# A change to a kernel

A Trainium2 kernel in raw Bass. Each change is traced through the code before it is run; then its result is given, and at the end why.

## The inputs

From the reference program:

~~~python
kernel_name = 'mk_lm_tower_d1_tok_ids512_r4_0ba816'
~~~

The reference program's inputs, by name, type and shape:

~~~text
x: int32 [8, 1024]
L0_tok_w: float32 [50257, 128]
L0_attn_Wq: float32 [128, 128]
L0_attn_Wk: float32 [128, 128]
L0_attn_Wv: float32 [128, 128]
L0_attn_Wo: float32 [128, 128]
L0_ffn_gate_w: float32 [64, 128]
L0_ffn_w1: float32 [64, 128, 64]
L0_ffn_w3: float32 [64, 128, 64]
L0_ffn_w2: float32 [64, 64, 128]
L0_ffn_sw1: float32 [128, 128]
L0_ffn_sw3: float32 [128, 128]
L0_ffn_sw2: float32 [128, 128]
~~~

## The kernel

This version passes the check below. Parts that the changes do not touch are left out, as marked.

~~~python
from contextlib import ExitStack
import concourse.bass as bass
from concourse import mybir
F32, BF16, I32, U32 = mybir.dt.float32, mybir.dt.bfloat16, mybir.dt.int32, mybir.dt.uint32
ALU = mybir.AluOpType
ACT = mybir.ActivationFunctionType
AX = mybir.AxisListType
P = 128
HEADS, HD = 8, 16
PAIRS = HEADS // 2
W = 64
EPS = 1e-5
SCALE = HD ** -0.5
NEG = -1e30
# ... lines 15 to 21 stand in the diff
    TILES = BATCH * SEQ // P
    SEQ_TILES = SEQ // P
    LOOPS = TILES // DEPTH - HEAD_ROUNDS
    EPAIRS = E // 2
    SLOTS = E * CAP
    VW = 2 * HD + 1
    assert D == P and SEQ_TILES % 8 == 0 and 2 * H == P and E == W
# ... lines 29 to 32 left out
    with ctx:
        def sb(name, shape, dt=F32):
            return ctx.enter_context(nc.sbuf_tensor(name, shape, dt))
        def sem(name):
            return ctx.enter_context(nc.semaphore(name))
# ... lines 38 to 40 left out
        before = sb("before", [P, P], BF16)
        count = sb("count", [P, E], BF16)
        onesb = sb("onesb", [P, P], BF16)
        masks = sb("masks", [P, 3 * P], BF16)
# ... lines 45 to 52 stand in the diff
        raw_gate = sb("raw_gate", [E, P])
        WqT, WkT, WvT, WoT = (sb(n, [P, P]) for n in ("WqT", "WkT", "WvT", "WoT"))
        gateT = sb("gateT", [P, E])
        shared13 = sb("shared13", [P, 2, P])
        shared2 = sb("shared2", [P, P])
        ids_i = sb("ids_i", [TILES, P], I32)
        ids_f = sb("ids_f", [TILES, P])
        idsT = sb("idsT", [P, TILES])
        hres = sb("hres", [P, TILES * P])
        x2T_all = sb("x2T_all", [P, TILES * P])
        slot_all = sb("slot_all", [P, 2 * TILES], I32)
# ... lines 64 to 70 stand in the diff
        QT = sb("QT", [P, 2, 2, 2, W])
        V = sb("V", [P, DEPTH, 2, PAIRS * VW])
        mx, nmx = sb("mx", [P, 2, PAIRS, 2]), sb("nmx", [P, 2, PAIRS, 2])
        prob = sb("prob", [P, 2, 2, PAIRS * P])
        probT = sb("probT", [P, 2, PAIRS * P])
# ... lines 76 to 85 stand in the diff
        pick = sb("pick", [P, 2, 2, E], BF16)
        tsum, trec = sb("tsum", [P, 1]), sb("trec", [P, 1])
        rank = sb("rank", [P, 2, E])
        pos, over, slotf = sb("pos", [P, 2]), sb("over", [P, 2]), sb("slotf", [P, 2])
        slot = sb("slot", [P, DEPTH, 2], I32)
        xs = sb("xs", [P, DEPTH, 4 * P])
# ... lines 92 to 101 stand in the diff
        ysel = sb("ysel", [P, 2 * DEPTH, 2, P])
        slot_next = sb("slot_next", [P, 2, 2 * DEPTH], I32)
# ... lines 104 to 110 stand in the diff
        def S(pair):
            return ps[:, pair, 0:2 * P]
        def PT(blk):
            return ps[:, 4 + blk, :]
        p_v = ps[:, 4, 0:2 * P]
        p_xT, p_mix = ps[:, 6, 0:P], ps[:, 6, P:3 * P]
        p_fold, p_x2T = ps[:, 6, P:2 * P], ps[:, 6, 2 * P:3 * P]
        p_q, p_k, p_log = ps[:, 6, 0:P], ps[:, 6, P:2 * P], ps[:, 6, 2 * P:2 * P + E]
        p_wo, p_rank = ps[:, 7, 0:P], ps[:, 7, P:P + E]
        p_o = ps[:, 7, 0:2 * PAIRS * VW]
        consts_ready = sem("consts_ready")
        pool_setup = sem("pool_setup")
        dve_setup = sem("dve_setup")
        weights_in = sem("weights_in")
        ids_in = sem("ids_in")
        shared_in = sem("shared_in")
        setup_T = sem("setup_T")
# ... lines 128 to 135 stand in the diff
        s_done, max_done, max_ready = sem("s_done"), sem("max_done"), sem("max_ready")
        p_ready, pT_done, pT_ready = sem("p_ready"), sem("pT_done"), sem("pT_ready")
# ... lines 138 to 145 stand in the diff
        scattered = [sem(f"scattered{r}") for r in range(DEPTH)]
# ... lines 147 to 165 stand in the diff
        def place(i, u, k):
            s = DEPTH * HEAD_ROUNDS + u - k
            return DEPTH * i + s, i + s // DEPTH, s % DEPTH
        def live(t):
            return not isinstance(t, int) or 0 <= t < TILES
        def past(t, lag):
            return not isinstance(t, int) or t >= lag
        def rounds(eng, step):
            for i in range(-HEAD_ROUNDS, 0):
                for u in range(DEPTH):
                    step(i, u)
            with eng.Fori(0, LOOPS) as i:
                for u in range(DEPTH):
                    step(i, u)
            for i in range(LOOPS, LOOPS + TAIL_ROUNDS):
                for u in range(DEPTH):
                    step(i, u)
        def tile_cols(t, n=P):
            return bass.ds(t * n, n)
        def pair_rounds(eng, step, depth):
            for u in range(DEPTH):
                step(0, u)
            with eng.Fori(1, EPAIRS // DEPTH) as i:
                for u in range(DEPTH):
                    step(i, u)
            for u in range(depth - 1):
                step(EPAIRS // DEPTH, u)
# ... lines 193 to 198 left out
        def _(sp):
            for n, w in enumerate((Wq, Wk, Wv, Wo)):
                sp.dma_start(raw[:, n, :], w).then_inc(weights_in, 16)
            sp.dma_start(raw_gate[:, :], gate_w).then_inc(weights_in, 16)
            sp.dma_start(ids_i[:, :], x.rearrange("b (n p) -> (b n) p", p=P)).then_inc(ids_in, 16)
            sp.wait_ge(consts_ready, 1)
            rows = P * 1024 // D
            for n in range(N_ZERO):
                sp.dma_start(xslots[n * rows:(n + 1) * rows, :].rearrange("(p a) d -> p (a d)", p=P),
                             zeros[:, :]).then_inc(zeroed, 16)
            sp.dma_start(yslots[SLOTS:SLOTS + 1, :], zeros[0:1, 0:D]).then_inc(zeroed, 16)
            sp.dma_start(shared13[:, 0, :], sw1).then_inc(shared_in, 16)
            sp.dma_start(shared13[:, 1, :], sw3).then_inc(shared_in, 16)
            sp.dma_start(shared2[:, :], sw2).then_inc(shared_in, 16)
            def load_weights(j, r):
                sp.dma_start(w13[:, r, :, 0, :], w1[bass.ds(j * 2, 2)].rearrange("e d h -> d e h")).then_inc(w_in[r], 16)
                sp.dma_start(w13[:, r, :, 1, :], w3[bass.ds(j * 2, 2)].rearrange("e d h -> d e h")).then_inc(w_in[r], 16)
                sp.dma_start(w2s[:, r, :], w2[bass.ds(j * 2, 2)].rearrange("e h d -> (e h) d")).then_inc(w_in[r], 16)
            def load_slots(j, r):
                sp.dma_start(xs[:, r, :].rearrange("p (e f) -> p e f", e=2),
                             xslots[bass.ds(j * (2 * CAP), 2 * CAP), :].rearrange("(e p i) d -> p e (i d)", e=2, i=2)
# ... lines 220 to 225 stand in the diff
                load_slots(r, r)
            def store_y(j, r):
                sp.wait_ge(y_ready, 2 * (j + 1))
                sp.dma_start(yslots[bass.ds(j * (2 * CAP), 2 * CAP), :].rearrange("(e p i) d -> p e (i d)", e=2, i=2),
                             ys[:, r, :].rearrange("p (e f) -> p e f", e=2)).then_inc(y_out[r], 16)
            def refill(j, r):
                if not isinstance(j, int) or j + DEPTH < EPAIRS:
                    sp.wait_ge(xsT_done, j + 1)
                    load_slots(j + DEPTH, r)
                if not isinstance(j, int) or 2 <= j < EPAIRS - 2:
                    sp.wait_ge(y_done, j - 1)
# ... lines 237 to 241 left out
            with sp.Fori(1, EPAIRS // DEPTH - 1) as i:
# ... lines 243 to 248 left out
            with sp.Fori(0, TILES // (2 * DEPTH)) as g:
                for b in range(2):
                    sp.wait_ge(comb, CREDIT + COMB_STEPS * (2 * g + b + 1))
                    sp.dma_start(out_rows[bass.ds((2 * g + b) * (DEPTH * P), DEPTH * P), :].rearrange("(n p) d -> p n d", p=P),
                                 acc[b].rearrange("p (n d) -> p n d", d=D)).then_inc(stored[b], 16)
            for b in range(2):
                sp.wait_ge(stored[b], CREDIT + 16 * (TILES // (2 * DEPTH)))
            sp.wait_ge(zeroed, 16 * (N_ZERO + 1))
        @block.gpsimd
        def _(pool):
# ... lines 259 to 281 left out
            link(pool.iota(expert_noi[:, :], pattern=[[1, E]], base=0, channel_multiplier=0))
            link(pool.memset(neghalf[:, :], -0.5))
            link(pool.memset(epscol[:, :], EPS))
            link(pool.memset(zero_i[:, :], 0))
# ... lines 286 to 329 stand in the diff
                                            in_offset=bass.IndirectOffsetOnAxis(ap=row_id[:, r:r + 1], axis=0)
                                            ).then_inc(gathered[r], 16)
                t, q, r = place(i, u, SCATTER)
                if live(t):
                    for k in range(2):
                        pool.indirect_dma_start(out=xslots[:, :],
                                                out_offset=bass.IndirectOffsetOnAxis(ap=slot[:, r, k:k + 1], axis=0),
                                                in_=x2[:, r, :], in_offset=None, bounds_check=SLOTS - 1,
                                                oob_is_err=False).then_inc(scattered[r], 16)
            rounds(pool, step)
            for r in range(DEPTH):
                pool.wait_ge(y_out[r], CREDIT + 16 * (EPAIRS // DEPTH))
            with pool.Fori(0, TILES // (2 * DEPTH)) as g:
                for b in range(2):
                    pool.wait_ge(slots_now, 2 * g + b + 1)
# ... lines 345 to 351 stand in the diff
                            pool.indirect_dma_start(
                                out=ysel[:, m, k, :], out_offset=None, in_=yslots[:, :],
# ... lines 354 to 356 left out
        def _(pe):
            pe.wait_ge(pool_setup, N_POOL_SETUP)
            pe.wait_ge(weights_in, 16 * N_WEIGHTS)
            for n in range(3):
                pe.transpose(ps[:, 0, n * P:(n + 1) * P], raw[:, n, :], ident[:, :])
            pe.transpose(ps[:, 2, 0:E], raw_gate[:, :], ident[0:E, 0:E]).then_inc(setup_T, 1)
            pe.wait_ge(dve_setup, 2)
            pe.transpose(ps[:, 1, 0:P], wo_perm[:, :], ident[:, :])
            pe.transpose(ps[:, 3, 0:TILES], ids_f[:, :], ident[0:TILES, 0:TILES]).then_inc(setup_T, 1)
            pe.wait_ge(dve_setup, N_DVE_SETUP)
            def score(i, u, pairs):
                t, q, r = place(i, u, SCORE)
                if not live(t):
                    return
                pe.wait_ge(qk_ready, t + 1)
                if past(t, 1):
                    pe.wait_ge(p_ready, PAIRS * (t - 1) + pairs[-1] + 1)
                c = P
                if r == 0:
                    start = (t % SEQ_TILES == 0) if isinstance(t, int) else (i & 1)
                    c = P - start * P
                for pair in pairs:
                    pe.matmul(S(pair), identb[:, :], masks[:, bass.ds(c, 2 * P)], start=True, stop=False)
                for blk in range(2):
                    for pair in pairs:
                        rows = slice(32 * pair, 32 * pair + 32)
                        c0 = (r % 2) * P + blk * W
                        mm = pe.matmul(S(pair)[:, blk * P:(blk + 1) * P],
                                       QT[rows, r % 2, blk, :, :].rearrange("p a q -> p (a q)"), KT[rows, c0:c0 + P],
                                       start=False, stop=(blk == 1))
                        if blk == 1:
                            mm.then_inc(s_done, 1)
# ... lines 389 to 393 left out
            def step(i, u):
                c, _, cr = place(i, u, PROJ)
                e, _, er = place(i, u, VALUE)
                f, _, fr = place(i, u, OUTP)
                g, _, gr = place(i, u, GATE)
                h, _, hr = place(i, u, ROUTE)
# ... lines 400 to 409 left out
                if live(c):
                    pe.wait_ge(xn_ready, c + 1)
                    pe.transpose(p_xT, xn[:, cr % 2, :], ident[:, :]).then_inc(xT_done, 1)
                if live(g):
                    pe.wait_ge(x2_ready, g + 1)
                    pe.transpose(p_x2T, x2[:, gr, :], ident[:, :]).then_inc(x2T_done, 1)
                if live(e):
                    pe.wait_ge(p_ready, PAIRS * (e + 1))
                    if past(e, 1):
# ... lines 419 to 422 left out
                score(i, u, (0, 1))
                if live(e):
                    if past(e, 1):
# ... lines 426 to 429 left out
                if live(f) or live(g):
                    pe.wait_ge(mix_ready, f + 1)
                if live(c):
                    cur = xnT[:, W + (cr % 2) * P:W + (cr % 2) * P + P]
                    pe.matmul(p_q, WqT[:, :], cur, start=True, stop=True)
# ... lines 435 to 441 stand in the diff
                    if past(f, 1):
                        pe.wait_ge(res_ready, f)
                    pe.matmul(p_wo, mixT[:, fr % 2, 0, :], WoT[:, :], start=True, stop=True).then_inc(wo_done, 1)
                if live(h):
                    pe.wait_ge(picking, PICK_STEPS * h + PICKED)
                    pe.wait_ge(counted, 2 * h)
                    if past(h, 1):
                        pe.wait_ge(rank_read, h)
                    pe.matmul(p_rank, onesb[:, :], count[:, :], start=True, stop=False)
                    pe.matmul(p_rank, before[:, :], pick[:, hr % 2, 0, :], start=False, stop=False)
                    pe.matmul(p_rank, before[:, :], pick[:, hr % 2, 1, :], start=False, stop=True).then_inc(rank_done, 1)
                if live(c):
                    if live(e):
                        pe.wait_ge(pT_ready, 2 * e + 1)
                    if past(c, 1):
                        pe.wait_ge(v_ready, c)
                    for blk in range(2):
# ... lines 459 to 464 stand in the diff
                    if live(h):
                        pe.wait_ge(rank_read, h + 1)
# ... lines 467 to 474 left out
            rounds(pe, step)
            pe.wait_ge(attn_ready, 2 * TILES)
            def pair_step(i, u):
                j, q, r = pair_place(i, u, 0)
                if pair_live(j):
                    pe.wait_ge(xs_in[r], 16 * (q + 1))
                    if past(j, 2):
                        pe.wait_ge(xsT_ready, j - 1)
                    for s in range(4):
                        mm = pe.transpose(ps[:, r % 2, s * P:(s + 1) * P], xs[:, r, s * P:(s + 1) * P], ident[:, :])
                    mm.then_inc(xsT_done, 1)
                j, q, r = pair_place(i, u, 1)
                if pair_live(j):
# ... lines 488 to 501 stand in the diff
                        mm = pe.transpose(ps[:, 4, n * P:(n + 1) * P],
                                          hid[:, r % 2, n, :, :].rearrange("p e h -> p (e h)"), ident[:, :])
                    mm.then_inc(hidT_done, 1)
                j, q, r = pair_place(i, u, 3)
                if pair_live(j):
                    pe.wait_ge(hidT_ready, j + 1)
                    if past(j, 1):
                        pe.wait_ge(y_ready, 2 * j)
                    for n in range(2):
                        for e in range(2):
                            rows = slice(e * H, (e + 1) * H)
                            c = (r % 2) * 2 * P + n * P
                            mm = pe.matmul(ps[:, 5 + e, c:c + P], hidT[rows, r % 2, n * P:(n + 1) * P],
                                           w2s[rows, r, :], start=True, stop=True)
# ... lines 516 to 530 stand in the diff
                                       start=True, stop=True)
                    mm.then_inc(sh2_done, 1)
        @block.vector
        def _(dve):
# ... lines 535 to 545 left out
            for n, wT in enumerate((WqT, WkT, WvT)):
                link(dve.tensor_copy(wT[:, :], ps[:, 0, n * P:(n + 1) * P]))
            link(dve.tensor_copy(gateT[:, :], ps[:, 2, 0:E]))
            dve.wait_ge(setup_T, 2)
            dve.tensor_copy(idsT[:, :], ps[:, 3, 0:TILES])
            link(dve.tensor_copy(WoT[:, :], ps[:, 1, 0:P]))
# ... lines 552 to 554 left out
            link(dve.tensor_tensor(fold2[:, :], ident[:, 0:W], ident[:, W:2 * W], ALU.add))
            view = ident[:, :].rearrange("p (g c) -> p g c", c=2 * HD)
            for a in range(2):
                link(dve.tensor_reduce(rowmask[:, a:a + 1], view[:, :, a * HD:(a + 1) * HD], AX.XY, ALU.add))
# ... lines 559 to 561 left out
            link(dve.memset(idx[:, :, :], 0.0))
            assert done[0] == N_DVE_SETUP
            def row_max(i, u, pair):
                t, q, r = place(i, u, SCORE)
                if live(t):
                    n = PAIRS * t + pair
                    dve.wait_ge(s_done, n + 1)
                    dve.tensor_reduce(mx[:, r % 2, pair, :], S(pair).rearrange("p (b k) -> p b k", b=2), AX.X,
                                      ALU.max).then_inc(max_done, 1)
                    dve.wait_ge(max_done, n + 1)
                    if past(t, 2):
                        dve.wait_ge(p_ready, n - 2 * PAIRS + 1)
                    dve.tensor_scalar(nmx[:, r % 2, pair, :], mx[:, r % 2, pair, :], -SCALE, None,
                                      ALU.mult).then_inc(max_ready, 1)
            def step(i, u):
                gt, gq, gr = place(i, u, GATHER)
                at, aq, ar = place(i, u, NORM1)
# ... lines 579 to 619 stand in the diff
                                      idx[:, b, :].unsqueeze(2).to_broadcast([P, 2, E]), ALU.is_equal).then_inc(picking, 1)
                row_max(i, u, 0)
# ... lines 622 to 660 stand in the diff
                    o = p_o.rearrange("p (b g c) -> p b g c", b=2, c=VW)
                    rr = rsum[:, r % 2, :].rearrange("p (b g) -> p b g", b=2)
                    dve.reciprocal(rr, o[:, :, :, 2 * HD]).then_inc(rsum_ready, 1)
                    dve.wait_ge(rsum_ready, t + 1)
                    if past(t, 2):
                        dve.wait_ge(fold_done, t - 1)
                    for a in range(2):
                        rows = slice(a * W, (a + 1) * W)
                        dve.tensor_tensor(
                            attn[rows, r % 2, :, a * W:(a + 1) * W].rearrange("p b (g d) -> p b g d", d=HD),
                            o[rows, :, :, a * HD:(a + 1) * HD],
                            rr[rows].unsqueeze(3).to_broadcast([W, 2, PAIRS, HD]), ALU.mult).then_inc(attn_ready, 1)
                t, q, r = place(i, u, ROUTE)
                if live(t):
                    n = RANK_STEPS * t
                    b = r % 2
                    dve.wait_ge(rank_read, t + 1)
                    dve.tensor_reduce(pos[:, :], rank[:, :, :], AX.X, ALU.add).then_inc(ranking, 1)
                    dve.wait_ge(ranking, n + 1)
                    dve.tensor_scalar(over[:, :], pos[:, :], float(CAP), float(2 * SLOTS), ALU.is_ge, ALU.mult)
                    dve.scalar_tensor_tensor(slotf[:, :], idx[:, b, :], float(CAP), pos[:, :], ALU.mult,
                                             ALU.add).then_inc(ranking, 1)
# ... lines 683 to 690 stand in the diff
            rounds(dve, step)
            for s in y_out:
                dve.engine_nop().then_inc(s, CREDIT)
# ... lines 694 to 715 stand in the diff
                    if past(j, DEPTH):
                        dve.wait_ge(y_out[r], CREDIT + 16 * q)
                    dve.tensor_copy(ys[:, r, 0:2 * P], ps[:, 5, (r % 2) * 2 * P:(r % 2 + 1) * 2 * P]).then_inc(y_ready, 1)
# ... lines 719 to 739 stand in the diff
                        m = b * DEPTH + n
                        a = acc[b][:, n * P:(n + 1) * P]
                        t = gg * DEPTH + n
                        c = COMB_STEPS * gg + 3 * n
                        dve.tensor_tensor(a, ps[:, 2, n * P:(n + 1) * P], hres[:, tile_cols(t)], ALU.add).then_inc(comb, 1)
                        dve.wait_ge(y_got[m], 32 * (g + 1))
                        for k in range(2):
                            dve.wait_ge(comb, CREDIT + c + k + 1)
                            ins = dve.scalar_tensor_tensor(a, ysel[:, m, k, :], gain_all[:, bass.ds(2 * t + k, 1)], a,
                                                           ALU.mult, ALU.add).then_inc(comb, 1)
                    dve.wait_ge(comb, CREDIT + COMB_STEPS * (gg + 1))
                    dve.wait_ge(slots_taken, gg + 1)
                    nxt = (gg + 2) & (TILES // DEPTH - 1)
# ... lines 753 to 755 left out
        def _(act):
            act.wait_ge(dve_setup, N_DVE_SETUP)
            def exps(i, u, pair):
                t, q, r = place(i, u, SCORE)
                if live(t):
                    act.wait_ge(max_ready, PAIRS * t + pair + 1)
                    if past(t, 2) and pair == 0:
                        act.wait_ge(pT_done, 2 * (t - 1))
                    for blk in range(2):
                        ins = act.activation(prob[:, r % 2, blk, pair * P:(pair + 1) * P],
                                             S(pair)[:, blk * P:(blk + 1) * P], ACT.Exp,
                                             bias=nmx[:, r % 2, pair, blk:blk + 1], scale=SCALE)
                    ins.then_inc(p_ready, 1)
            def copy_pT(i, u, blk):
                t, q, r = place(i, u, VALUE)
                if live(t):
                    act.wait_ge(pT_done, 2 * t + blk + 1)
                    if past(t, 1):
                        act.wait_ge(o_done, 2 * t + blk - 1)
                    act.copy(probT[:, blk, :], PT(blk)).then_inc(pT_ready, 1)
# ... lines 776 to 782 stand in the diff
                        act.wait_ge(v_done, c)
                        act.wait_ge(qk_done, c)
                if live(f):
                    act.wait_ge(fold_done, f + 1)
                    if past(f, 2):
                        act.wait_ge(wo_done, f - 1)
                if live(g):
# ... lines 790 to 796 stand in the diff
                    act.copy(xnT[:, W + (cr % 2) * P:W + (cr % 2 + 1) * P], p_xT).then_inc(xT_ready, 1)
                if live(f) or live(g):
                    lo, hi = (0 if live(f) else 1), (2 if live(g) else 1)
                    act.copy(mixT[:, fr % 2, lo:hi, :], p_mix.rearrange("p (n c) -> p n c", n=2)[:, lo:hi, :]
                             ).then_inc(mix_ready, 1)
# ... lines 802 to 805 left out
                if live(g):
                    act.wait_ge(log_done, g + 1)
                    if past(g, 2):
                        act.wait_ge(picking, PICK_STEPS * (g - 1))
                if live(c):
                    act.wait_ge(qk_done, c + 1)
                    if past(c, 1):
                        act.wait_ge(s_done, PAIRS * c)
                    for a in range(2):
                        act.activation(QT[:, cr % 2, :, a, :], p_q.rearrange("p (b q) -> p b q", b=2), ACT.Identity,
                                       scale=rowmask[:, a:a + 1])
# ... lines 817 to 819 left out
                if live(g):
                    act.activation(elog[:, gr % 2, :], p_log, ACT.Exp, scale=-1.0).then_inc(elog_ready, 1)
                exps(i, u, 2)
                exps(i, u, 3)
                if live(c):
                    act.wait_ge(v_done, c + 1)
                    if past(c, DEPTH):
# ... lines 827 to 829 left out
            rounds(act, step)
            def pair_step(i, u):
                j, q, r = pair_place(i, u, 0)
                if pair_live(j):
                    act.wait_ge(xsT_done, j + 1)
                    if past(j, 2):
                        act.wait_ge(up_done, j - 1)
                    act.copy(xsT[:, r % 2, :], ps[:, r % 2, :]).then_inc(xsT_ready, 1)
# ... lines 838 to 847 stand in the diff
                    if past(j, 2):
                        act.wait_ge(y_done, j - 1)
                    act.copy(hidT[:, r % 2, :], ps[:, 4, 0:2 * P]).then_inc(hidT_ready, 1)
                j, q, r = pair_place(i, u, 3)
                if pair_live(j):
                    act.wait_ge(y_done, j + 1)
                    if past(j, DEPTH):
                        act.wait_ge(y_out[r], CREDIT + 16 * q)
                    act.copy(ys[:, r, 2 * P:4 * P], ps[:, 6, (r % 2) * 2 * P:(r % 2 + 1) * 2 * P]).then_inc(y_ready, 1)
            pair_rounds(act, pair_step, 4)
            act.wait_ge(y_ready, 2 * EPAIRS)
# ... lines 859 to 866 stand in the diff
def kernel(**inputs):
# ... lines 868 to 883 left out
~~~

## The check

Each version is built for the chip and then run in the instruction-level simulator with its race detector on. The run must end, and the outputs must be finite and agree with the reference within bounds. A version can fail by a data race, a semaphore race, a deadlock, NaN or inf, wrong values, a read of memory that it has not written, or a refusal by the build. The simulator fills memory that was never written with NaN and refuses most reads of bytes that still belong to an earlier tile.

## Change 1, to the kernel above

~~~diff
--- before.py
+++ after.py
@@ -15,7 +15,7 @@
 CAP, ROUTE_SCALE = 256, 2.5
 DEPTH = 4
 HEAD_ROUNDS, TAIL_ROUNDS = 3, 3
-GATHER, NORM1, PROJ, SCORE, VALUE, OUTP, NORM2, GATE, ROUTE, SCATTER = range(10)
+GATHER, NORM1, PROJ, SCORE, VALUE, _, OUTP, NORM2, GATE, ROUTE, SCATTER = range(11)
 def lm_tower(nc, x, tok_w, Wq, Wk, Wv, Wo, gate_w, w1, w3, w2, sw1, sw3, sw2, out):
     BATCH, SEQ = x.shape
     E, D, H = w1.shape
@@ -45,8 +45,8 @@
         rowmask = sb("rowmask", [P, 2])
         expert_no = sb("expert_no", [P, E])
         expert_noi = sb("expert_noi", [P, E], I32)
-        neghalf = sb("neghalf", [P, 1])
-        epscol = sb("epscol", [P, 1])
+        neghalf = sb("neghalf", [P, 2])
+        epscol = sb("epscol", [P, 2])
         zeros = sb("zeros", [P, 1024])
         raw = sb("raw", [P, 4, P])
         wo_perm = sb("wo_perm", [P, P])
@@ -64,7 +64,9 @@
         gain_all = sb("gain_all", [P, 2 * TILES])
         row_id = sb("row_id", [P, DEPTH], I32)
         hg = sb("hg", [P, DEPTH, P])
-        st1, mv1, rs1 = sb("st1", [P, DEPTH, 6]), sb("mv1", [P, DEPTH, 2]), sb("rs1", [P, DEPTH, 2])
+        st1, st2 = sb("st1", [P, 6]), sb("st2", [P, 6])
+        mv = sb("mv", [P, 2, 2, 2])
+        rs = sb("rs", [P, 2, 2, 2])
         xn = sb("xn", [P, 2, P])
         xnT = sb("xnT", [P, W + 2 * P])
         KT = sb("KT", [P, W + 2 * P])
@@ -76,10 +78,10 @@
         rsum = sb("rsum", [P, 2, 2 * PAIRS])
         attn = sb("attn", [P, 2, 2, P])
         mixT = sb("mixT", [P, 2, 2, P])
-        st2, mv2, rs2 = sb("st2", [P, DEPTH, 6]), sb("mv2", [P, DEPTH, 2]), sb("rs2", [P, DEPTH, 2])
         x2 = sb("x2", [P, DEPTH, P])
         elog = sb("elog", [P, 2, E])
-        sc1, sc = sb("sc1", [P, E]), sb("sc", [P, E])
+        negd = sb("negd", [P, E])
+        negs = sb("negs", [P, 2])
         top = sb("top", [P, 8])
         topi = sb("topi", [P, 8], U32)
         idx = sb("idx", [P, 2, 2])
@@ -92,10 +94,7 @@
         w13 = sb("w13", [P, DEPTH, 2, 2, H])
         w2s = sb("w2s", [P, DEPTH, P])
         xsT = sb("xsT", [P, 2, 4 * P])
-        ex = sb("ex", [P, 4, H])
-        ex1 = sb("ex1", [P, 4, H])
-        sg = sb("sg", [P, 4, H])
-        act1 = sb("act1", [P, 4, H])
+        silu = sb("silu", [P, 2, 4, H])
         hid = sb("hid", [P, 2, 2, 2, H])
         hidT = sb("hidT", [P, 2, 2 * P])
         ys = sb("ys", [P, DEPTH, 4 * P])
@@ -104,7 +103,7 @@
         slot_now = sb("slot_now", [P, 2, 2 * DEPTH], I32)
         zero_i = sb("zero_i", [P, 2 * DEPTH], I32)
         gate_scratch = sb("gate_scratch", [P, 1])
-        e3, r3 = xsT[:, 0, :], xsT[:, 1, :]
+        silu3 = [xsT[:, 0, :], xsT[:, 1, :]]
         hT3 = [prob[:, 0, 0, :], prob[:, 0, 1, :]]
         acc = [prob[:, 1, 0, :], prob[:, 1, 1, :]]
         ps = ctx.enter_context(nc.psum_tensor("ps", [P, 8, 512], F32))
@@ -128,8 +127,8 @@
         zeroed = sem("zeroed")
         id_picked = sem("id_picked")
         gathered = [sem(f"gathered{r}") for r in range(DEPTH)]
-        res_saved = sem("res_saved")
-        ln1, rstd1, xn_ready = sem("ln1"), sem("rstd1"), sem("xn_ready")
+        res_saved = [sem(f"res_saved{r}") for r in range(DEPTH)]
+        ln1, rstd, xn_ready = sem("ln1"), sem("rstd"), sem("xn_ready")
         xT_done, xT_ready = sem("xT_done"), sem("xT_ready")
         qk_done, qk_ready = sem("qk_done"), sem("qk_ready")
         v_done, v_ready = sem("v_done"), sem("v_ready")
@@ -138,8 +137,9 @@
         o_done, rsum_ready, attn_ready = sem("o_done"), sem("rsum_ready"), sem("attn_ready")
         fold_done, mix_ready = sem("fold_done"), sem("mix_ready")
         wo_done, res_ready = sem("wo_done"), sem("res_ready")
-        ln2, rstd2, x2_ready = sem("ln2"), sem("rstd2"), sem("x2_ready")
-        x2T_done, x2T_saved, counted = sem("x2T_done"), sem("x2T_saved"), sem("counted")
+        ln2, x2_ready = sem("ln2"), sem("x2_ready")
+        x2T_done, counted = sem("x2T_done"), sem("counted")
+        x2T_saved = [sem(f"x2T_saved{b}") for b in range(2)]
         log_done, elog_ready = sem("log_done"), sem("elog_ready")
         picking = sem("picking")
         rank_done, rank_read, ranking = sem("rank_done"), sem("rank_read"), sem("ranking")
@@ -147,19 +147,18 @@
         xs_in = [sem(f"xs_in{r}") for r in range(DEPTH)]
         w_in = [sem(f"w_in{r}") for r in range(DEPTH)]
         xsT_done, xsT_ready = sem("xsT_done"), sem("xsT_ready")
-        up_done, ex_ready, gating = sem("up_done"), sem("ex_ready"), sem("gating")
+        up_done, silu_ready, hid_ready = sem("up_done"), sem("silu_ready"), sem("hid_ready")
         hidT_done, hidT_ready = sem("hidT_done"), sem("hidT_ready")
         y_done, y_ready = sem("y_done"), sem("y_ready")
         y_out = [sem(f"y_out{r}") for r in range(DEPTH)]
         slots_now, slots_taken = sem("slots_now"), sem("slots_taken")
         y_got = [sem(f"y_got{r}") for r in range(2 * DEPTH)]
-        sh_done, e3_ready, gate3 = sem("sh_done"), sem("e3_ready"), sem("gate3")
+        sh_done, silu3_ready, hT3_ready = sem("sh_done"), sem("silu3_ready"), sem("hT3_ready")
         sh2_done, comb, ysel_free = sem("sh2_done"), sem("comb"), sem("ysel_free")
         stored = [sem(f"stored{b}") for b in range(2)]
         LN_STEPS, RSTD_STEPS = 2, 2
-        PICK_STEPS, PICKED = 9, 7
+        PICK_STEPS, PICKED = 9, 6
         RANK_STEPS = 5
-        GATE_STEPS = 4
         COMB_STEPS = 3 * DEPTH
         CREDIT = 1
         N_POOL_SETUP, N_DVE_SETUP, N_WEIGHTS, N_ZERO = 14, 15, 5, SLOTS * D // (P * 1024)
@@ -220,6 +219,16 @@
                              ).then_inc(xs_in[r], 16)
             for r in range(DEPTH):
                 load_weights(r, r)
+            def step(i, u):
+                t, q, r = place(i, u, NORM1)
+                if live(t):
+                    sp.wait_ge(gathered[r], 16 * (q + 1))
+                    sp.dma_start(hres[:, tile_cols(t)], hg[:, r, :]).then_inc(res_saved[r], 16)
+                t, q, r = place(i, u, GATE)
+                if live(t):
+                    sp.wait_ge(mix_ready, t + 3)
+                    sp.dma_start(x2T_all[:, tile_cols(t)], mixT[:, r % 2, 1, :]).then_inc(x2T_saved[r % 2], 16)
+            rounds(sp, step)
             for r in range(DEPTH):
                 sp.wait_ge(scattered[r], 32 * (TILES // DEPTH))
             for r in range(DEPTH):
@@ -286,44 +295,38 @@
             link(pool.memset(count[:, :], 0.0))
             link(pool.memset(xnT[:, :], 0.0))
             assert done[0] == N_POOL_SETUP
-            def rstd(mv, rs, steps, t, r):
-                pool.tensor_tensor(rs[:, r, 0:1], mv[:, r, 1:2], epscol[:, :], ALU.add).then_inc(steps, 1)
-                pool.wait_ge(steps, RSTD_STEPS * t + 1)
-                pool.tensor_tensor(rs[:, r, 1:2], rs[:, r, 0:1], neghalf[:, :], ALU.pow).then_inc(steps, 1)
             def step(i, u):
                 t, q, r = place(i, u, GATHER)
                 if live(t):
                     pool.wait_ge(id_picked, t + 1)
                     if past(t, DEPTH):
                         pool.wait_ge(xn_ready, t - DEPTH + 1)
-                        pool.wait_ge(res_saved, t - DEPTH + 1)
-                t, q, r = place(i, u, ROUTE)
-                if live(t):
-                    pool.wait_ge(mix_ready, t + 3)
+                        pool.wait_ge(res_saved[r], 16 * q)
                 t, q, r = place(i, u, SCATTER)
                 if live(t):
                     pool.wait_ge(ranking, RANK_STEPS * (t + 1))
                     if isinstance(t, int) and t == 0:
                         pool.wait_ge(zeroed, 16 * (N_ZERO + 1))
+                a, _, ar = place(i, u, NORM1)
+                b, _, _ = place(i, u, NORM2)
+                n = RSTD_STEPS * a
+                if live(a) or live(b):
+                    lo, hi = (0 if live(a) else 1), (2 if live(b) else 1)
+                    if live(a):
+                        pool.wait_ge(ln1, LN_STEPS * (a + 1))
+                    if live(b):
+                        pool.wait_ge(ln2, LN_STEPS * (b + 1))
+                    pool.tensor_tensor(rs[:, ar % 2, 0, lo:hi], mv[:, ar % 2, lo:hi, 1], epscol[:, lo:hi],
+                                       ALU.add).then_inc(rstd, 1)
+                    pool.wait_ge(rstd, n + 1)
+                    pool.tensor_tensor(rs[:, ar % 2, 1, lo:hi], rs[:, ar % 2, 0, lo:hi], neghalf[:, lo:hi],
+                                       ALU.pow).then_inc(rstd, 1)
+                t, q, r = place(i, u, SCATTER)
+                if live(t):
                     pool.wait_ge(rank_done, t + 1)
                     pool.tensor_tensor(count[:, :], count[:, :], pick[:, r % 2, 0, :], ALU.add).then_inc(counted, 1)
                     pool.wait_ge(counted, 2 * t + 1)
                     pool.tensor_tensor(count[:, :], count[:, :], pick[:, r % 2, 1, :], ALU.add).then_inc(counted, 1)
-                t, q, r = place(i, u, NORM1)
-                if live(t):
-                    pool.wait_ge(gathered[r], 16 * (q + 1))
-                    pool.wait_ge(ln1, LN_STEPS * (t + 1))
-                    rstd(mv1, rs1, rstd1, t, r)
-                t, q, r = place(i, u, NORM2)
-                if live(t):
-                    pool.wait_ge(ln2, LN_STEPS * (t + 1))
-                    rstd(mv2, rs2, rstd2, t, r)
-                t, q, r = place(i, u, NORM1)
-                if live(t):
-                    pool.tensor_copy(hres[:, tile_cols(t)], hg[:, r, :]).then_inc(res_saved, 1)
-                t, q, r = place(i, u, ROUTE)
-                if live(t):
-                    pool.tensor_copy(x2T_all[:, tile_cols(t)], mixT[:, r % 2, 1, :]).then_inc(x2T_saved, 1)
                 t, q, r = place(i, u, GATHER)
                 if live(t):
                     pool.indirect_dma_start(out=hg[:, r, :], out_offset=None, in_=tok_w[:, :],
@@ -345,7 +348,7 @@
                     pool.wait_ge(ysel_free, CREDIT + 2 * g + b)
                     pool.tensor_tensor(slot_now[:, b, :], slot_next[:, b, :], zero_i[:, :], ALU.add).then_inc(slots_taken, 1)
                     pool.wait_ge(slots_taken, 2 * g + b + 1)
-                    pool.tensor_tensor(gate_scratch[:, :], neghalf[:, :], epscol[:, :], ALU.add)
+                    pool.tensor_tensor(gate_scratch[:, :], neghalf[:, 0:1], epscol[:, 0:1], ALU.add)
                     for n in range(DEPTH):
                         m = b * DEPTH + n
                         for k in range(2):
@@ -435,7 +438,6 @@
                     pe.matmul(p_k, WkT[:, :], cur, start=True, stop=True).then_inc(qk_done, 1)
                 if live(g):
                     pe.matmul(p_log, mixT[:, gr % 2, 1, :], gateT[:, :], start=True, stop=True).then_inc(log_done, 1)
-                score(i, u, (2, 3))
                 if live(e - 1):
                     pe.wait_ge(attn_ready, 2 * e)
                 if live(f):
@@ -459,6 +461,7 @@
                         c0 = (cr % 2) * P + blk * W
                         mm = pe.matmul(p_v[:, blk * P:(blk + 1) * P], xnT[:, c0:c0 + P], WvT[:, :], start=True, stop=True)
                     mm.then_inc(v_done, 1)
+                score(i, u, (2, 3))
                 if live(e):
                     if live(f):
                         pe.wait_ge(res_ready, f + 1)
@@ -488,14 +491,14 @@
                     pe.wait_ge(w_in[r], 48 * (q + 1))
                     pe.wait_ge(xsT_ready, j + 1)
                     if past(j, 2):
-                        pe.wait_ge(gating, GATE_STEPS * (j - 1))
+                        pe.wait_ge(hid_ready, j - 1)
                     for s in range(4):
                         mm = pe.matmul(ps[:, 2 + r % 2, s * P:(s + 1) * P], xsT[:, r % 2, s * P:(s + 1) * P],
                                        w13[:, r, s // 2, :, :], start=True, stop=True)
                     mm.then_inc(up_done, 1)
                 j, q, r = pair_place(i, u, 2)
                 if pair_live(j):
-                    pe.wait_ge(gating, GATE_STEPS * (j + 1))
+                    pe.wait_ge(hid_ready, j + 1)
                     if past(j, 1):
                         pe.wait_ge(hidT_ready, j)
                     for n in range(2):
@@ -516,15 +519,17 @@
                     mm.then_inc(y_done, 1)
             pair_rounds(pe, pair_step, 4)
             pe.wait_ge(shared_in, 48)
+            for b in range(2):
+                pe.wait_ge(x2T_saved[b], 16 * (TILES // 2))
             pe.wait_ge(y_ready, 2 * EPAIRS)
             with pe.Fori(0, TILES // (2 * DEPTH)) as g:
                 for b in range(2):
-                    pe.wait_ge(gate3, CREDIT + GATE_STEPS * (2 * g + b))
+                    pe.wait_ge(hT3_ready, CREDIT + 2 * g + b)
                     cols = bass.ds((2 * g + b) * (DEPTH * P), DEPTH * P)
                     for n in range(2):
                         mm = pe.matmul(ps[:, n, :], shared13[:, n, :], x2T_all[:, cols], start=True, stop=True)
                     mm.then_inc(sh_done, 1)
-                    pe.wait_ge(gate3, CREDIT + GATE_STEPS * (2 * g + b + 1))
+                    pe.wait_ge(hT3_ready, CREDIT + 2 * g + b + 1)
                     pe.wait_ge(comb, CREDIT + COMB_STEPS * (2 * g + b))
                     for n in range(DEPTH):
                         mm = pe.matmul(ps[:, 2, n * P:(n + 1) * P], hT3[b][:, n * P:(n + 1) * P], shared2[:, :],
@@ -579,41 +584,39 @@
                 bt, bq, br = place(i, u, NORM2)
                 t, q, r = place(i, u, ROUTE)
                 n, b = PICK_STEPS * t, r % 2
+                ab = ar % 2
                 if live(at):
                     dve.wait_ge(gathered[ar], 16 * (aq + 1))
                 if live(bt):
                     dve.wait_ge(res_ready, bt + 1)
                 if live(t):
                     dve.wait_ge(elog_ready, t + 1)
-                    dve.tensor_scalar(sc1[:, :], elog[:, b, :], 1.0, None, ALU.add).then_inc(picking, 1)
+                    dve.tensor_scalar(negd[:, :], elog[:, b, :], -1.0, -1.0, ALU.mult, ALU.add).then_inc(picking, 1)
                 if live(at):
-                    dve.bn_stats(st1[:, ar, :], hg[:, ar, :]).then_inc(ln1, 1)
+                    dve.bn_stats(st1[:, :], hg[:, ar, :]).then_inc(ln1, 1)
                 if live(bt):
-                    dve.bn_stats(st2[:, br, :], hres[:, tile_cols(bt)]).then_inc(ln2, 1)
+                    dve.bn_stats(st2[:, :], hres[:, tile_cols(bt)]).then_inc(ln2, 1)
                     dve.wait_ge(ln2, LN_STEPS * bt + 1)
                 if live(at):
                     dve.wait_ge(ln1, LN_STEPS * at + 1)
                 if live(t):
                     dve.wait_ge(picking, n + 1)
-                    dve.reciprocal(sc[:, :], sc1[:, :]).then_inc(picking, 1)
-                if live(at):
-                    dve.bn_aggr(mv1[:, ar, :], st1[:, ar, :]).then_inc(ln1, 1)
-                if live(bt):
-                    dve.bn_aggr(mv2[:, br, :], st2[:, br, :]).then_inc(ln2, 1)
-                if live(t):
-                    dve.wait_ge(picking, n + 2)
                 if live(gt):
                     if past(gt, DEPTH):
                         dve.wait_ge(gathered[gr], 16 * gq)
                     dve.tensor_copy(row_id[:, gr:gr + 1], idsT[:, bass.ds(gt, 1)]).then_inc(id_picked, 1)
-                if live(t):
-                    dve.max(top[:, :], sc[:, :]).then_inc(picking, 1)
-                    dve.wait_ge(picking, n + 3)
-                    dve.tensor_scalar(tsum[:, :], top[:, 0:1], top[:, 1:2], 1e-20, ALU.add, ALU.add).then_inc(picking, 1)
-                    dve.max_index(topi[:, :], top[:, :], sc[:, :]).then_inc(picking, 1)
+                if live(at):
+                    dve.bn_aggr(mv[:, ab, 0, :], st1[:, :]).then_inc(ln1, 1)
+                if live(bt):
+                    dve.bn_aggr(mv[:, ab, 1, :], st2[:, :]).then_inc(ln2, 1)
+                if live(t):
+                    dve.max(top[:, :], negd[:, :]).then_inc(picking, 1)
+                    dve.wait_ge(picking, n + 2)
+                    dve.reciprocal(negs[:, :], top[:, 0:2]).then_inc(picking, 1)
+                    dve.max_index(topi[:, :], top[:, :], negd[:, :]).then_inc(picking, 1)
+                    dve.wait_ge(picking, n + 4)
+                    dve.tensor_copy(idx[:, b, :], topi[:, 0:2]).then_inc(picking, 1)
                     dve.wait_ge(picking, n + 5)
-                    dve.tensor_copy(idx[:, b, :], topi[:, 0:2]).then_inc(picking, 1)
-                    dve.wait_ge(picking, n + 6)
                     if past(t, 2):
                         dve.wait_ge(counted, 2 * (t - 1))
                     dve.tensor_tensor(pick[:, b, :, :], expert_no[:, :].unsqueeze(1).to_broadcast([P, 2, E]),
@@ -622,39 +625,41 @@
                 row_max(i, u, 1)
                 t, q, r = place(i, u, NORM1)
                 if live(t):
-                    dve.wait_ge(rstd1, RSTD_STEPS * (t + 1))
+                    dve.wait_ge(rstd, RSTD_STEPS * (t + 1))
                     if past(t, 2):
                         dve.wait_ge(xT_done, t - 1)
-                    dve.tensor_scalar(xn[:, r % 2, :], hg[:, r, :], mv1[:, r, 0:1], rs1[:, r, 1:2], ALU.subtract,
+                    dve.tensor_scalar(xn[:, r % 2, :], hg[:, r, :], mv[:, r % 2, 0, 0:1], rs[:, r % 2, 1, 0:1], ALU.subtract,
                                       ALU.mult).then_inc(xn_ready, 1)
                 t, q, r = place(i, u, NORM2)
                 if live(t):
-                    dve.wait_ge(rstd2, RSTD_STEPS * (t + 1))
+                    dve.wait_ge(rstd, RSTD_STEPS * (t + NORM2 - NORM1 + 1))
                     if past(t, DEPTH):
                         dve.wait_ge(x2T_done, t - DEPTH + 1)
                         dve.wait_ge(scattered[r], 32 * q)
-                    dve.tensor_scalar(x2[:, r, :], hres[:, tile_cols(t)], mv2[:, r, 0:1], rs2[:, r, 1:2], ALU.subtract,
+                    dve.tensor_scalar(x2[:, r, :], hres[:, tile_cols(t)], mv[:, r % 2, 1, 0:1], rs[:, r % 2, 1, 1:2], ALU.subtract,
                                       ALU.mult).then_inc(x2_ready, 1)
                 t, q, r = place(i, u, ROUTE)
                 if live(t):
                     n = PICK_STEPS * t
+                    dve.tensor_scalar(tsum[:, :], negs[:, 0:1], negs[:, 1:2], -1e-20, ALU.add, ALU.add).then_inc(picking, 1)
+                    dve.wait_ge(picking, n + 7)
                     dve.reciprocal(trec[:, :], tsum[:, :]).then_inc(picking, 1)
                     dve.wait_ge(picking, n + 8)
-                    dve.tensor_scalar(gain_all[:, tile_cols(t, 2)], top[:, 0:2], trec[:, 0:1], ROUTE_SCALE, ALU.mult,
+                    dve.tensor_scalar(gain_all[:, tile_cols(t, 2)], negs[:, :], trec[:, 0:1], ROUTE_SCALE, ALU.mult,
                                       ALU.mult).then_inc(picking, 1)
-                row_max(i, u, 2)
-                row_max(i, u, 3)
                 h, _, hr = place(i, u, ROUTE)
                 t, q, r = place(i, u, OUTP)
                 if live(h):
                     dve.wait_ge(rank_done, h + 1)
                 if live(t):
                     dve.wait_ge(wo_done, t + 1)
-                    dve.wait_ge(res_saved, t + 1)
+                    dve.wait_ge(res_saved[r], 16 * (q + 1))
                     dve.tensor_tensor(hres[:, tile_cols(t)], p_wo, hres[:, tile_cols(t)], ALU.add).then_inc(res_ready, 1)
                 if live(h):
                     dve.tensor_tensor(rank[:, :, :], p_rank.unsqueeze(1).to_broadcast([P, 2, E]), pick[:, hr % 2, :, :],
                                       ALU.mult).then_inc(rank_read, 1)
+                row_max(i, u, 2)
+                row_max(i, u, 3)
                 t, q, r = place(i, u, VALUE)
                 if live(t):
                     dve.wait_ge(o_done, 2 * (t + 1))
@@ -683,8 +688,6 @@
                     dve.wait_ge(ranking, n + 2)
                     dve.tensor_tensor(slotf[:, :], slotf[:, :], over[:, :], ALU.add).then_inc(ranking, 1)
                     dve.wait_ge(ranking, n + 3)
-                    if past(t, DEPTH):
-                        dve.wait_ge(scattered[r], 32 * q)
                     dve.tensor_scalar(slot_all[:, tile_cols(t, 2)], slotf[:, :], float(SLOTS), None,
                                       ALU.min).then_inc(ranking, 1)
                     dve.tensor_copy(slot[:, r, :], slotf[:, :]).then_inc(ranking, 1)
@@ -694,22 +697,15 @@
             def pair_step(i, u):
                 j, q, r = pair_place(i, u, 1)
                 if pair_live(j):
-                    n = GATE_STEPS * j
                     b = r % 2
                     up = ps[:, 2 + b, :].rearrange("p (s a h) -> p s a h", s=4, a=2)
-                    dve.wait_ge(ex_ready, j + 1)
-                    dve.tensor_scalar(ex1[:, :, :], ex[:, :, :], 1.0, None, ALU.add).then_inc(gating, 1)
-                    dve.wait_ge(gating, n + 1)
-                    dve.reciprocal(sg[:, :, :], ex1[:, :, :]).then_inc(gating, 1)
-                    dve.wait_ge(gating, n + 2)
-                    dve.tensor_tensor(act1[:, :, :], up[:, :, 0, :], sg[:, :, :], ALU.mult).then_inc(gating, 1)
-                    dve.wait_ge(gating, n + 3)
+                    dve.wait_ge(silu_ready, j + 1)
                     if past(j, 2):
                         dve.wait_ge(hidT_done, j - 1)
                     dve.tensor_tensor(hid[:, b, :, :, :].rearrange("p n e h -> p e n h"),
                                       up[:, :, 1, :].rearrange("p (e n) h -> p e n h", e=2),
-                                      act1[:, :, :].rearrange("p (e n) h -> p e n h", e=2),
-                                      ALU.mult).then_inc(gating, 1)
+                                      silu[:, b, :, :].rearrange("p (e n) h -> p e n h", e=2),
+                                      ALU.mult).then_inc(hid_ready, 1)
                 j, q, r = pair_place(i, u, 3)
                 if pair_live(j):
                     dve.wait_ge(y_done, j + 1)
@@ -719,21 +715,15 @@
             pair_rounds(dve, pair_step, 4)
             for b in range(2):
                 dve.tensor_copy(slot_next[:, b, :], slot_all[:, b * 2 * DEPTH:(b + 1) * 2 * DEPTH]).then_inc(slots_now, 1)
-            for s in (gate3, comb, *stored):
+            for s in (hT3_ready, comb, *stored):
                 dve.engine_nop().then_inc(s, CREDIT)
             for b in range(2):
                 dve.engine_nop().then_inc(ysel_free, 1)
             with dve.Fori(0, TILES // (2 * DEPTH)) as g:
                 for b in range(2):
                     gg = 2 * g + b
-                    dve.wait_ge(e3_ready, gg + 1)
-                    dve.tensor_scalar(e3, e3, 1.0, None, ALU.add).then_inc(gate3, 1)
-                    dve.wait_ge(gate3, CREDIT + GATE_STEPS * gg + 1)
-                    dve.reciprocal(r3, e3).then_inc(gate3, 1)
-                    dve.wait_ge(gate3, CREDIT + GATE_STEPS * gg + 2)
-                    dve.tensor_tensor(r3, ps[:, 0, :], r3, ALU.mult).then_inc(gate3, 1)
-                    dve.wait_ge(gate3, CREDIT + GATE_STEPS * gg + 3)
-                    dve.tensor_tensor(hT3[b], ps[:, 1, :], r3, ALU.mult).then_inc(gate3, 1)
+                    dve.wait_ge(silu3_ready, gg + 1)
+                    dve.tensor_tensor(hT3[b], ps[:, 1, :], silu3[b], ALU.mult).then_inc(hT3_ready, 1)
                     dve.wait_ge(sh2_done, gg + 1)
                     dve.wait_ge(stored[b], CREDIT + 16 * g)
                     for n in range(DEPTH):
@@ -776,7 +766,7 @@
             def step(i, u):
                 c, _, cr = place(i, u, PROJ)
                 f, _, fr = place(i, u, OUTP)
-                g, _, gr = place(i, u, GATE)
+                g, gq, gr = place(i, u, GATE)
                 if live(c):
                     act.wait_ge(xT_done, c + 1)
                     if past(c, 1):
@@ -790,7 +780,7 @@
                     act.wait_ge(x2T_done, g + 1)
                     if past(g, 2):
                         act.wait_ge(log_done, g - 1)
-                        act.wait_ge(x2T_saved, g - 1)
+                        act.wait_ge(x2T_saved[gr % 2], 16 * (2 * gq + gr // 2))
                 if live(c):
                     if cr % 2:
                         act.copy(xnT[:, 0:W], p_xT[:, W:P])
@@ -838,10 +828,11 @@
                 j, q, r = pair_place(i, u, 1)
                 if pair_live(j):
                     act.wait_ge(up_done, j + 1)
-                    if past(j, 1):
-                        act.wait_ge(gating, GATE_STEPS * j)
-                    act.activation(ex[:, :, :], ps[:, 2 + r % 2, :].rearrange("p (s a h) -> p s a h", s=4, a=2)[:, :, 0, :],
-                                   ACT.Exp, scale=-1.0).then_inc(ex_ready, 1)
+                    if past(j, 2):
+                        act.wait_ge(hid_ready, j - 1)
+                    act.activation(silu[:, r % 2, :, :],
+                                   ps[:, 2 + r % 2, :].rearrange("p (s a h) -> p s a h", s=4, a=2)[:, :, 0, :],
+                                   ACT.Silu).then_inc(silu_ready, 1)
                 j, q, r = pair_place(i, u, 2)
                 if pair_live(j):
                     act.wait_ge(hidT_done, j + 1)
@@ -859,8 +850,7 @@
             with act.Fori(0, TILES // (2 * DEPTH)) as g:
                 for b in range(2):
                     act.wait_ge(sh_done, 2 * g + b + 1)
-                    act.wait_ge(gate3, CREDIT + GATE_STEPS * (2 * g + b))
-                    act.activation(e3, ps[:, 0, :], ACT.Exp, scale=-1.0).then_inc(e3_ready, 1)
+                    act.activation(silu3[b], ps[:, 0, :], ACT.Silu).then_inc(silu3_ready, 1)
 _INS = ['x', 'L0_tok_w', 'L0_attn_Wq', 'L0_attn_Wk', 'L0_attn_Wv', 'L0_attn_Wo', 'L0_ffn_gate_w', 'L0_ffn_w1',
         'L0_ffn_w3', 'L0_ffn_w2', 'L0_ffn_sw1', 'L0_ffn_sw3', 'L0_ffn_sw2']
 _OUTS = [((8, 1024, 128), 'float32')]
~~~

### Trace

1. Diff, in order.
 - Stages: OUTP 5→6, NORM2 7, GATE 8, ROUTE 9, SCATTER 10.
 - neghalf/epscol become [P,2]. st1/st2 are single; mv and rs are [P,2,2,2].
 - negd/negs replace sc1/sc. silu replaces ex/ex1/sg/act1. silu3 aliases xsT.
 - Semaphores: res_saved[4], x2T_saved[2], one rstd, silu_ready, hid_ready, silu3_ready, hT3_ready; PICKED is 6.
 - SP gains a round loop copying hg→hres and mixT→x2T_all.
 - Pool loses those copies and merges both rstd chains.
 - PE: score(2,3) moves after p_v; new waits on hid_ready, x2T_saved, hT3_ready.
 - DVE: new picking order, row_max(2,3) moved, ROUTE's scattered wait removed, both gates cut to one product.
 - ACT: Silu twice, new x2T_saved value, a gate3 wait removed.

2. Stages. TILES is 64, LOOPS 13. With step number s, t = s-k. The loop starts at s=12, where SCATTER t=2 and ROUTE t=3, so every tile is live. The last step is 4*18+3=75; SCATTER of tile 63 is at 73, so three tail rounds suffice. The largest loop GATHER is 4*12+15=63. OUTP to GATE is still 2 apart, so `mixT[:, fr % 2, ...]` suits both. mix_ready reaches f+1 = g+3 in the step, which is SP's `mix_ready, t + 3`.

3. Does fold at e-2 break attn? DVE writing attn for e waits `fold_done, t - 1`, the fold of e-2, now in the same step. PE's `if live(e - 1): pe.wait_ge(attn_ready, 2 * e)` guards bank 7 by requiring e-1, finished by DVE a step earlier. The fold lines are left out, but ACT waits `fold_done, f + 1` before the mix copy, and PE needs that copy mid-step, so fold precedes DVE's late attn without depending on it. No cycle shows.

4. SP copies. hg→hres follows `gathered[r], 16 * (q + 1)`. Gather of t=4 (q=1, r=0) waits `res_saved[r], 16 * q` = 16, tile 0's full count. OUTP of tile 0 waits 16, of tile 4 waits 32. The Trainium skill's page on DMA says only the full 16 means all data landed, and that two in-flight DMAs on one semaphore can fill each other's count. Here the next hg copy needs a gather that waited for the previous full count, so they never overlap.

5. x2T_saved. ACT for g waits `16 * (2 * gq + gr // 2)`: g=2 gives 16 on b=0 (tile 0); g=5 gives 32 on b=1 (tiles 1, 3); g=63 gives 16*31 on b=1. That is exactly the same-parity tiles below g, so one DMA per semaphore is in flight. PE later waits 16*32 on both before reading x2T_all. Can SP block the chain? Its gather came from Pool's prior step and its mix_ready from ACT's current one; ACT's wait concerns SP two steps earlier. No loop.

6. Merged rstd. Pool runs once per step from a=0, so rstd is 2a at entry; `rstd, n + 1` orders add before pow. NORM1 waits 2(t+1). NORM2's tile is b=a-6, so `RSTD_STEPS * (t + NORM2 - NORM1 + 1)` = 2(t+7) matches. Six is even, so ar%2 equals br%2. For a<6, lo:hi is 0:1, so mv's unwritten half is not read; in the tail it is 1:2.

7. Could Pool overwrite rs while DVE still uses it? Tile a+2 writes the same half after `ln1, LN_STEPS * (a + 1)` for a+2, incremented by bn_aggr issued on DVE after xn of a and x2 of the paired tile. The skill's PSUM page calls VectorE's queue strict FIFO, and increments fire on completion. In the tail ln2 does the same. mv and st1/st2 are rewritten only after DVE waited for rstd, which implies the reads ended.

8. Picking: negd n+1, max n+2, reciprocal n+3, max_index n+4, idx n+5, pick n+6, tsum n+7, trec n+8, gain n+9. Each reader waits for its producer: max after n+1, reciprocal after n+2, idx after n+4, pick after n+5; negs was covered by n+4. PICKED=6 and nine steps agree. Signs: negd = -(1+e^-x), so its maximum is the largest score; negs = -score; tsum and trec are negative; gain is positive. Values hold.

9. Removed `scattered[r], 32 * q` in ROUTE: does slot[:, r] lose its guard? NORM2 of the same tile, two steps earlier on DVE, waits that same value on that same r. For t=4, r=0, it waits 32, both scatters of tile 0. Tile 0's scatter is at step 10 and NORM2 of 4 at step 11, so this is satisfiable too.

10. score(2,3) later on PE. ACT blocks on `s_done, PAIRS * c` before QT, in the same step, so what precedes score(2,3) must not need ACT after that point. p_wo needs mix_ready (before it) and DVE's previous res_ready. Rank needs picking (elog from the previous step) and counted; counted now needs Pool past rstd, which needs DVE's bn_aggr, which precedes pick. p_v needs `v_ready, c`, from the prior step, and `pT_ready, 2 * e + 1`. The copy_pT call sites are in lines left out; exps(0/1) and they fit before the QT block, but this cannot be read off. row_max(2,3) waits s_done after rank_read; PE waits rank_read only after score(2,3). No printed cycle.

11. Banks: scores use 2 and 3, p_v bank 4. DVE waits rank_done before reading p_wo in bank 7, as PE's rank writes there; PE's p_o waits res_ready and rank_read. Moved max reads stay in banks 2 and 3.

12. Pool order: count now follows rstd, needing rank_done of h-1 from PE's previous step. DVE's id_picked precedes bn_aggr and needs nothing from Pool in the step.

13. Pair phase: ACT writes silu[b] after `hid_ready, j - 1`, so tile j-2 was read. DVE waits silu_ready, which also ends ACT's bank 2+b read. PE reuses the bank after hid_ready j-1. DVE's product has one PSUM input. Silu is among the functions the skill lists, with PSUM input allowed; whether the simulator computes it the skill does not say.

14. Shared phase. hT3_ready starts at CREDIT 1. PE writes banks 0 and 1 at gg after 1+gg, hence after DVE's product gg-1, itself after ACT's Silu. ACT's dropped wait is implied by sh_done. silu3[b] at gg was last read at gg-2. hT3[b] is protected by DVE's `sh2_done, gg + 1` each trip. xsT's last PE readers precede sh_done on PE.

15. Space: four 1 KiB buffers become one 2 KiB silu, other stats shrink; neghalf/epscol grow a few bytes. No squeeze.

16. Weighing: no printed line gives a fault. The riskiest new access is Pool's rs rewrite against DVE's scalar reads, closed by the ln1/ln2 waits behind DVE's FIFO; next is slot without its own wait, closed by NORM2's scattered wait. The residual doubt is the unseen ACT order in step 10 and Silu. A pass is expected.

Verdict before the run: it passes the check (chance of passing: 82 in 100).

### Result

The version failed with a data race.

~~~text
PsumBankConflict: PSUM bank conflict (core 0): PE WRITE(ps) and the earlier DVE READ(ps) both use PSUM bank 7, partitions 0-31, and nothing orders them: the earlier instruction is DVE instruction #2180 and engine PE is only synchronized with DVE instructions through #2179.
Prior Instruction I-3944 : DVE TensorTensor out=[dt.float32@rank_set:[[128, 128], [1, 128]]] in=[dt.float32@ps_set+3712:[[4096, 128], [0, 2], [1, 64]], dt.bfloat16@pick_set+128:[[256, 128], [1, 128]]] op=AluOpType.mult  update:S[rank_read]++1
Current Instruction I-2241 :  PE Matmult wait:S[res_ready]>=63 out=[dt.float32@ps_set+3584:[[4096, 128], [1, 128]]] in=[dt.float32@WoT_set:[[128, 128], [1, 128]], dt.float32@mixT_set+256:[[512, 128], [1, 128]]] start_tensor_calc=True stop_tensor_calc=True tile_size=(128, 128) tile_position=(0, 0)  update:S[wo_done]++1
~~~

## Trying a fix

PE's matmul into `p_wo` waits `res_ready` >= 63, so it is OUTP tile 63, at step 69. The earlier DVE product reads `p_rank`, also in bank 7, with odd pick slot: ROUTE tile 59, at step 68. DVE raises `res_ready` to 63 just before that read (#2179, then #2180), so PE's wait misses it. Normally the previous step's `rank_read, h + 1`, ahead of `p_o`, covers it, but that stands under `if live(e)`. Adding the empty stage in `range(11)` moved OUTP 63 from step 68 to 69; at step 68 VALUE would be tile 64, so the wait is skipped. `p_rank`'s own `rank_read, h` comes after `p_wo`. The repair must wait for `rank_read` >= h before `p_wo`, where both writes' needs meet, keeping the stage shift. The printed `p_rank` and `p_o` writes are covered.

~~~diff
--- before.py
+++ after.py
@@ -444,4 +444,6 @@
                     if past(f, 1):
                         pe.wait_ge(res_ready, f)
+                    if past(h, 1):
+                        pe.wait_ge(rank_read, h)
                     pe.matmul(p_wo, mixT[:, fr % 2, 0, :], WoT[:, :], start=True, stop=True).then_inc(wo_done, 1)
                 if live(h):
~~~

At step 69, h is 60, so `rank_read` >= 60 covers tile 59's read. That increment belongs to DVE's previous step and needs nothing from the current `p_wo`, so no cycle arises; `past(h, 1)` skips the early tiles. Space and counts stay the same. No later `p_wo` exists, and `p_rank` keeps its own wait. The remaining risk is that the pair and shared phases, including `ACT.Silu`, come after the fault and may hide another one. Chance of passing: 82 in 100.

The patched version passed the check.

The run confirms that the added `rank_read` wait orders the conflicting accesses, and that no later fault fails the check; the patched version was not run on a chip. The patch cures the fault. In the loop the value is one that PE has already waited for, so the wait adds no order there; it matters at step 69. Nothing of the change is given up. The previous step's `rank_read, h + 1` wait could instead be taken out of `if live(e)`; that form was not run.

## Why change 1 failed

The rule is in the message and the Trainium skill's page on PSUM: two engines must not use one bank and quadrant together, disjoint columns included. The page reports wrong reads and `PSUM_COLLISION`, so on a chip this overlap could give wrong values or that error (not run).

Before the change a second wait protected these lines as well. `if live(e - 1): pe.wait_ge(attn_ready, 2 * e)` covers the product, because attn follows it on DVE. There f equals e-1, so that wait is present whenever `p_wo` is. Now f is e-2, and in the last `p_wo` step e is 65, so it drops out.

The trace in hindsight. Step 11 stopped short: "DVE waits rank_done before reading p_wo in bank 7, as PE's rank writes there; PE's p_o waits res_ready and rank_read." It never took the remaining pair, the next step's `p_wo` write against the preceding `rank_read` product. It assumed the guards hold in every step.

Step 3 saw OUTP become e-2 and said that the `if live(e - 1)` wait "guards bank 7". That is false in step 69, and it never asked in which steps that condition drops out while `p_wo` is still live. All of these lines are printed. Of the tail, step 2 checked only that it is long enough.

Step 10 is also wrong in "PE waits rank_read only after score(2,3)": `pe.wait_ge(rank_read, h)` stands before `p_rank`, ahead of the moved score. That slip hides no deadlock, since it asks for the previous tile. Step 16's "no printed line gives a fault" is therefore false, and its pass does not follow. Its doubts about the unseen ACT order and Silu did not come true: the patched version leaves both as they were and passes the check.

To carry over. When a pipeline stage is shifted, list for each PSUM bank the waits that sit under another stage's `live(...)`, and evaluate them in the first and last steps where only one of the two stages is live. A wait on one DVE instruction does not cover the next one that reads the same bank.
